# A change to a kernel

A Trainium2 kernel in raw Bass. Each change is traced through the code before it is run; then its result is given, and at the end why.

## The inputs

The reference program's inputs, by name, type and shape:

~~~text
x: float32 [1, 4096, 512]
ctx_1024: float32 [1, 3202, 512]
itok_BxS2_4_31999: int32 [1, 3202]
ctxb_2048x64: float32 [1, 3202, 64]
L0_xattn_A: float32 [64, 64]
L0_xattn_Bmat: float32 [512, 64]
L0_xattn_Cmat: float32 [64, 512]
L0_xattn_W_in: float32 [512, 512]
L0_xattn_b_in: float32 [512]
L0_xattn_W_qkv: float32 [1536, 512]
L0_xattn_b_qkv: float32 [1536]
L0_xattn_W_o: float32 [512, 512]
L0_xattn_b_o: float32 [512]
L0_xattn_W_prog: float32 [512, 64]
L0_xattn_b_prog: float32 [512]
L0_xattn_g1: float32 [512]
L0_xattn_beta1: float32 [512]
L0_xattn_g2: float32 [512]
L0_xattn_beta2: float32 [512]
~~~

## The kernel

This version passes the check below. Parts that the changes do not touch are left out, as marked.

~~~python
from contextlib import ExitStack
import concourse.bass as bass
from concourse import mybir
F32 = mybir.dt.float32
F32R = mybir.dt.float32r
I32 = mybir.dt.int32
ALU = mybir.AluOpType
ACT = mybir.ActivationFunctionType
AX_X = mybir.AxisListType.X
P = 128
T = 4096
KEYS = 3202
NT = -(-KEYS // P)
KPAD = NT * P
H = 512
FC = H // P
NH = 8
HD = H // NH
SD = 64
EPS = 1e-5
SCALE = HD ** -0.5
GT = 2
GW = GT * P
X_G = T // GW
C_G = KPAD // GW
NG = X_G + C_G
QB = 512
QT = QB // P
PAIRS = NH // 2
BLOCKS = T // QB
UNITS = BLOCKS * PAIRS
NJ = NT // 2
PAD_SCORE = -2.0 ** 100
TAIL = 6 * QB
TAIL_N = KEYS - TAIL
NM = 6 * QT + 2
M_BEFORE = [[], [0 + 1], [4], [6], [8], [10], [12], [14], [16], [18], [20], [22], []]
M_MID = [[], [2], [], [], [], [24], [25], [], [], [], [], [], []]
M_AFTER = [[0], [3], [5], [7], [9], [11], [13], [15], [17], [19], [21], [23], []]
M_ORDER = [m for j in range(NJ) for m in M_BEFORE[j] + M_MID[j] + M_AFTER[j]]
V_TILES = [11, 13, 15, 17, 19, 21, 23, 24, 25]
P_TILES = [t for t in range(NT) if t not in V_TILES]
PT_SLOTS = 4
LCH = 16
NCH = T // LCH
TOL2 = 2.0 ** -38
MOD_LO = 96
def wait(eng, sem, value):
    if value > 0:
        eng.wait_ge(sem, value)
def projected(n):
    return 4 * (n + 1) if n < X_G else 4 * X_G + 6 * (n + 1 - X_G)
def added_by(n):
    u, t = divmod(n, NT)
    tiles = V_TILES if t in V_TILES else P_TILES
    return t in V_TILES, len(tiles) * u + tiles.index(t) + 1
def build(nc, x, ctx, ctxb, w_qkv_t, w_o_t, w_in, bmat, w_prog_t, a_t, cmat, cols, bo_rows, b_prog, out):
    es = ExitStack()
    with es:
        base = -(-nc.sbuf_base // 32) * 32
        es.enter_context(nc.sbuf_tensor("arena", [P, 53200], F32))
        def at(name, shape, offset, dt=F32):
            return nc.alloc_sbuf_tensor_at(name, shape, dt, offset=base + 4 * offset)
        def sem(name):
            return es.enter_context(nc.semaphore(name))
        q_scratch = nc.dram_tensor("q_scratch", [BLOCKS, 2, PAIRS, P, QB], F32).ap()
        o_scratch = nc.dram_tensor("o_scratch", [BLOCKS, 2, PAIRS, P, QB], F32).ap()
        VV = PAIRS * 2 * KPAD
        RR = VV + NT * H
        kk = at("kk", [P, PAIRS, 2, KPAD], 0, F32R)
        v = at("v", [P, NT, H], VV)
        w3 = at("w3", [P, 3, FC, H], VV)
        win_sb = at("win_sb", [P, FC, H], VV + 12 * H)
        b_sb = at("b_sb", [P, FC, SD], VV + 16 * H)
        xs = (at("xs0", [P, GT, H], RR + 10240), at("xs1", [P, GT, H], VV + 24 * H))
        wkv = at("wkv", [P, 2, 2, FC, H], RR, F32R)
        n0 = at("n0", [P, 2, FC, GW], RR + 8192, F32R)
        def wq(lo):
            return kk[:, 0, lo, 0:FC * H].rearrange("p (c n) -> p c n", c=FC)
        def q_stage(slot, lo):
            return kk[:, 1 + slot, lo, 0:FC * GW].rearrange("p (c k) -> p c k", c=FC)
        def n_part(slot, lo):
            return kk[:, :, lo, TAIL:KPAD] if slot else n0[:, lo]
        qh = [at("qh0", [P, QB], RR + 11264, F32R)] + [at(f"qh{i}", [P, QB], RR + QB * (i - 1), F32R) for i in (1, 2, 3)]
        ql = [at(f"ql{i}", [P, QB], RR + 1536 + QB * i, F32R) for i in (0, 1)]
        sh = [at(f"sh{i}", [P, QB], RR + 2560 + QB * i, F32R) for i in (0, 1)]
        ost = at("ost", [P, 2, QB], RR + 3584, F32R)
        pt = at("pt", [P, PT_SLOTS, 2 * QB], RR + 4608)
        accv = at("accv", [P, 2 * QB], RR + 8704)
        accp = at("accp", [P, 2 * QB], RR + 9728)
        oraw = at("oraw", [P, QB], RR + 10752)
        mxp = at("mxp", [P, QT, HD + 1], RR + 11776)
        mx_part = at("mx_part", [P, QT, 2, 7], RR + 12040)
        rden = at("rden", [P, QB], RR + 12096)
        ones_row = at("ones_row", [P, P], RR + 12608, F32R)
        ident = at("ident", [P, P], RR + 12736)
        ones = at("ones", [P, HD], RR + 12864)
        w_u = at("w_u", [P, FC, SD], RR + 12928)
        col = at("col", [P, 8, FC], RR + 13184)
        small = at("small", [P, 48], RR + 13216)
        stats = small[:, 0:12].rearrange("p (t s) -> p t s", t=GT)
        mv = small[:, 12:16].rearrange("p (t s) -> p t s", t=GT)
        ve = small[:, 16:18]
        yi = small[:, 18:20].bitcast(I32)
        ya = small[:, 20:24].rearrange("p (s t) -> p s t", s=2)
        yb = small[:, 24:26]
        nmr = small[:, 26:30].rearrange("p (s t) -> p s t", s=2)
# ... lines 108 to 146 left out
        s_to = s_all[:, 1:T + 1].rearrange("p (c k) -> p k c", k=LCH)
        g1, be1, g2, be2, bq, bk, bv_, bin_ = (col[:, i, :] for i in range(8))
        ps = es.enter_context(nc.psum_tensor("ps", [P, 8, 512], F32))
        cols_loaded = sem("cols_loaded"); w_loaded = [sem("wq_loaded"), sem("wk_loaded"), sem("wv_loaded")]
        win_loaded = sem("win_loaded")
        consts = sem("consts"); ones_set = sem("ones_set")
        bias_mm = sem("bias_mm"); bias_ready = sem("bias_ready")
        wu_mm = sem("wu_mm"); wu_raw = sem("wu_raw"); cu_mm = sem("cu_mm"); wu_ready = sem("wu_ready")
        wq_hi = sem("wq_hi"); wq_lo = sem("wq_lo"); w_scaled = sem("w_scaled"); wkv_hi = sem("wkv_hi"); wkv_lo = sem("wkv_lo")
        xs_loaded = [sem("xs_loaded_0"), sem("xs_loaded_1")]
        ln_step = sem("ln_step"); ln_ready = sem("ln_ready"); normed = sem("normed"); turned = sem("turned")
        n_hi = sem("n_hi"); n_ready = sem("n_ready"); proj_done = sem("proj_done")
        q_hi = sem("q_hi"); q_ready = sem("q_ready"); q_stored = [sem("q_stored_0"), sem("q_stored_1")]
        v_ready = sem("v_ready"); k_hi = sem("k_hi"); k_ready = sem("k_ready")
        qh_loaded = [sem(f"qh_loaded_{i}") for i in range(4)]; ql_loaded = [sem(f"ql_loaded_{i}") for i in range(2)]
        max_done = sem("max_done"); max_taken = sem("max_taken"); max_ready = sem("max_ready")
        max_turned = sem("max_turned"); shift_ready = sem("shift_ready")
        scored = sem("scored"); exped = sem("exped"); pv_done = sem("pv_done")
        added_v = sem("added_v"); added_p = sem("added_p"); summed = sem("summed"); sum_spread = sem("sum_spread")
# ... lines 166 to 179 left out
        s_hi = sem("s_hi"); s_lo = sem("s_lo"); f_done = sem("f_done"); f_added = sem("f_added"); stored = sem("stored")
        block = es.enter_context(nc.Block())
        def halves(ap):
            return ap.rearrange("p (c k) -> p c k", c=2)
        def scan_halves():
            return ((h, slice(h * NCH // 2, (h + 1) * NCH // 2)) for h in (0, 1))
        @block.sync
        def _(sp):
            def load_xs(n):
                wait(sp, turned, 2 * (n - 1))
                src = x.rearrange("(g t p) f -> g p t f", p=P, t=GT)[n] if n < X_G \
                    else ctx.rearrange("(g t p) f -> g p t f", p=P, t=GT)[n - X_G]
                sp.dma_start(xs[n % 2][:, :, :], src).then_inc(xs_loaded[n % 2], 16)
            def store_q(n):
                sp.wait_ge(q_ready, FC * (n + 1))
                b, half = n // 2, n % 2
                for lo in (0, 1):
                    sp.dma_start(q_scratch[b, lo].rearrange("c p k -> p c k")[:, :, half * GW:(half + 1) * GW],
                                 q_stage(n % 2, lo).bitcast(F32)).then_inc(q_stored[n % 2], 16)
            def load_qh(w):
                b, p = divmod(w, PAIRS)
                sp.dma_start(qh[w % 4][:, :].bitcast(F32), q_scratch[b, 0, p]).then_inc(qh_loaded[w % 4], 16)
            def load_ql(w):
                b, p = divmod(w, PAIRS)
                sp.dma_start(ql[w % 2][:, :].bitcast(F32), q_scratch[b, 1, p]).then_inc(ql_loaded[w % 2], 16)
            sp.dma_start(col[:, :, :], cols).then_inc(cols_loaded, 16)
            load_xs(0)
            sp.dma_start(w3[:, 0], w_qkv_t[:, 0]).then_inc(w_loaded[0], 16)
            load_xs(1)
            sp.dma_start(b_sb[:, :, :], bmat).then_inc(win_loaded, 16)
            sp.dma_start(win_sb[:, :, :], w_in).then_inc(win_loaded, 16)
            sp.dma_start(w3[:, 1], w_qkv_t[:, 1]).then_inc(w_loaded[1], 16)
            sp.dma_start(w3[:, 2], w_qkv_t[:, 2]).then_inc(w_loaded[2], 16)
            for n in range(2, NG):
                load_xs(n)
                if n - 2 < X_G:
                    store_q(n - 2)
                if n == X_G + 4:
                    for half in (0, 1):
                        sp.wait_ge(q_stored[half], 32 * (X_G // 2))
                    load_qh(0)
            sp.wait_ge(proj_done, projected(NG - 1))
            load_ql(0)
            for w in (1, 2, 3):
                load_qh(w)
            def store_o(u):
                b, p = divmod(u, PAIRS)
                sp.wait_ge(o_lo, u + 1)
                sp.dma_start(o_scratch[b].rearrange("l c p k -> c p l k")[p], ost[:, :, :].bitcast(F32)).then_inc(o_stored, 16)
            def load_og(d):
                for lo in (0, 1):
                    src = o_scratch[d // 2, lo].rearrange("c p k -> p c k")[:, :, (d % 2) * GW:(d % 2 + 1) * GW]
                    sp.dma_start(og[:, d % 2, lo].bitcast(F32), src).then_inc(og_loaded[d % 2], 16)
            def load_x2(d):
                sp.dma_start(xb[:, d % 2], x.rearrange("(g t p) f -> g p t f", p=P, t=GT)[d])\
                    .then_inc(x2_loaded[d % 2], 16)
            for u in range(UNITS):
                wait(sp, scored, NT * u)
                if u + 1 < UNITS:
                    load_ql(u + 1)
# ... lines 240 to 257 left out
            for half in (0, 1):
                sp.dma_start(at_sb[:, half * SD:(half + 1) * SD], a_t).then_inc(mod_loaded, 16)
            store_o(UNITS - 1)
            sp.wait_ge(o_stored, 16 * UNITS)
# ... lines 262 to 272 left out
        def _(pool):
            nc.gpsimd.memset(ident[:, :], 0.0).then_inc(consts, 1)
            pool.wait_ge(consts, 1)
            nc.gpsimd.affine_select(out=ident[:, :], in_=ident[:, :], compare_op=ALU.not_equal, fill=1.0,
                                    base=0, pattern=[[-1, P]], channel_multiplier=1).then_inc(consts, 1)
            nc.gpsimd.memset(ones[:, :], 1.0)
            nc.gpsimd.memset(mxp[:, :, :], 0.0)
            nc.gpsimd.memset(pad[:, :], PAD_SCORE)
            nc.gpsimd.memset(ones_row[:, :].bitcast(F32), 0.0).then_inc(ones_set, 1)
            pool.wait_ge(ones_set, 1)
            nc.gpsimd.memset(pad[0:KEYS - (NT - 1) * P, :], 0.0)
            nc.gpsimd.memset(ones_row[0:1, :].bitcast(F32), 1.0)
            nc.gpsimd.memset(ones_row[HD:HD + 1, :].bitcast(F32), 1.0).then_inc(ones_set, 1)
            pool.wait_ge(ones_set, 2)
            for w in (1, 2):
                pool.wait_ge(bias_mm, w + 1)
                for c in range(FC):
                    nc.gpsimd.tensor_scalar(w3[:, w, c], w3[:, w, c], g1[:, c:c + 1], None, ALU.mult)\
                        .then_inc(w_scaled, 1)
                for c in range(FC):
                    pool.wait_ge(wkv_hi, FC * (w - 1) + (c + 1))
                    nc.gpsimd.tensor_tensor(wkv[:, w - 1, 1, c], w3[:, w, c], wkv[:, w - 1, 0, c].bitcast(F32),
                                            ALU.subtract).then_inc(wkv_lo, 1)
            pool.wait_ge(proj_done, projected(NG - 1))
            for slot in (0, 1):
                ins = nc.gpsimd.memset(sh[slot][:, :].bitcast(F32), 0.0)
            ins.then_inc(ones_set, 1)
            def add_tile(u, t):
                n = NT * u + t
                pool.wait_ge(exped, n + 1)
                if t == P_TILES[0]:
                    wait(pool, summed, u)
                    nc.gpsimd.tensor_copy(accp[:, :], pt[:, n % PT_SLOTS]).then_inc(added_p, 1)
                else:
                    pool.wait_ge(added_p, added_by(n)[1] - 1)
                    nc.gpsimd.tensor_tensor(accp[:, :], accp[:, :], pt[:, n % PT_SLOTS], ALU.add).then_inc(added_p, 1)
            def low_o(u):
                pool.wait_ge(o_hi, u + 1)
                nc.gpsimd.tensor_tensor(ost[:, 1], oraw[:, :], ost[:, 0].bitcast(F32), ALU.subtract).then_inc(o_lo, 1)
            for u in range(UNITS):
                for t in P_TILES:
                    add_tile(u, t)
                    if t == 16 and u > 0:
                        low_o(u - 1)
            low_o(UNITS - 1)
            pool.wait_ge(bo_ready, 1)
            for d in range(X_G):
                pool.wait_ge(x2_loaded[d % 2], 16 * (d // 2 + 1))
                for t in range(GT):
                    ins = nc.gpsimd.tensor_tensor(xb[:, d % 2, t], xb[:, d % 2, t], bo[:, :], ALU.add)
                ins.then_inc(xb_ready, 1)
            for d in range(X_G):
                pool.wait_ge(s_hi, d + 1)
                nc.gpsimd.tensor_tensor(s1[SD:2 * SD, d % 2], s_all[:, d * GW + 1:(d + 1) * GW + 1],
                                        s1[0:SD, d % 2].bitcast(F32), ALU.subtract).then_inc(s_lo, 1)
        @block.scalar
        def _(act):
            def norm(n):
                act.wait_ge(ln_ready, n + 1)
                for t in range(GT):
                    ins = nc.scalar.activation(xs[n % 2][:, t], xs[n % 2][:, t], ACT.Identity,
                                               bias=nmr[:, n % 2, t:t + 1], scale=ya[:, n % 2, t:t + 1])
                ins.then_inc(normed, 1)
            def high_n(n):
                if n > 1:
                    act.wait_ge(proj_done, projected(n - 2))
                for k in (0, 1):
                    act.wait_ge(turned, 2 * n + (k + 1))
                    nc.scalar.activation(n_part(n % 2, 0)[:, 2 * k:2 * k + 2], halves(ps[:, k, :]), ACT.Copy)\
                        .then_inc(n_hi, 1)
            def high_q(n):
                wait(act, q_stored[n % 2], 32 * (n // 2))
                if n == 0:
                    act.wait_ge(bias_ready, 1)
                for c in range(FC):
                    act.wait_ge(proj_done, projected(n - 1) + (c + 1))
                    nc.scalar.activation(q_stage(n % 2, 0)[:, c], ps[:, 2 + c, 0:GW], ACT.Identity,
                                         bias=bqkv[:, 0, c:c + 1]).then_inc(q_hi, 1)
            def take_v(g, t):
                act.wait_ge(proj_done, projected(X_G + g - 1) + (1, 4)[t])
                nc.scalar.activation(v[:, GT * g + t], ps[:, 7, :], ACT.Copy).then_inc(v_ready, 1)
            def high_k(g, c):
                act.wait_ge(proj_done, projected(X_G + g - 1) + (2, 3, 5, 6)[c])
                nc.scalar.activation(kk[:, c, 0, g * GW:(g + 1) * GW], ps[:, 2 + c % 3, 0:GW], ACT.Identity,
                                     bias=bqkv[:, 1, c:c + 1]).then_inc(k_hi, 1)
            act.wait_ge(cols_loaded, 16)
            act.wait_ge(w_loaded[0], 16)
            for c in range(FC):
                nc.scalar.activation(wq(0)[:, c], w3[:, 0, c], ACT.Identity, scale=g1[:, c:c + 1]).then_inc(wq_hi, 1)
            norm(0)
            norm(1)
            high_n(0)
            for n in range(NG):
                if n + 2 < NG:
                    norm(n + 2)
                if n + 1 < NG:
                    high_n(n + 1)
                if n < X_G:
                    high_q(n)
                    if 5 <= n < 13:
                        w, c = divmod(n - 5, FC)
                        act.wait_ge(w_scaled, n - 4)
                        nc.scalar.activation(wkv[:, w, 0, c], w3[:, w + 1, c], ACT.Copy).then_inc(wkv_hi, 1)
                else:
                    g = n - X_G
                    if g == 0:
                        act.wait_ge(bias_ready, 2)
                        act.wait_ge(wkv_lo, 2 * FC)
                    take_v(g, 0)
                    high_k(g, 0)
                    high_k(g, 1)
                    take_v(g, 1)
                    high_k(g, 2)
                    high_k(g, 3)
            def shift(w):
                act.wait_ge(max_turned, w + 1)
                if w == 0:
                    act.wait_ge(ones_set, 3)
                nc.scalar.activation(sh[w % 2][0:HD + 1, :], ps[0:HD + 1, 7, :], ACT.Copy, scale=-1.0)\
                    .then_inc(shift_ready, 1)
            def exp_tile(u, t):
                n = NT * u + t
                act.wait_ge(scored, n + 1)
                if n >= PT_SLOTS:
                    act.wait_ge(pv_done, n - PT_SLOTS + 1)
                    by_v, count = added_by(n - PT_SLOTS)
                    act.wait_ge(added_v if by_v else added_p, count)
                b = 2 * (t % 2)
                src = ps[:, b:b + 2, :].rearrange("p a k -> p (a k)")
# ... lines 402 to 404 left out
                else:
                    nc.scalar.activation(pt[:, n % PT_SLOTS], src, ACT.Exp, scale=SCALE).then_inc(exped, 1)
            def take_o(u):
                act.wait_ge(pv_done, NT * (u + 1))
                wait(act, o_lo, u)
                nc.scalar.activation(oraw[:, :], ps[:, 6, :], ACT.Copy).then_inc(o_taken, 1)
            def high_o(u):
                act.wait_ge(o_scaled, u + 1)
                wait(act, o_stored, 16 * u)
                nc.scalar.activation(ost[:, 0], oraw[:, :], ACT.Copy).then_inc(o_hi, 1)
            shift(0)
# ... lines 416 to 431 left out
            def norm2(d):
                act.wait_ge(ln2_ready, d + 1)
                wait(act, n2_turned, 2 * d)
                for t in range(GT):
                    ins = nc.scalar.activation(xn[:, t], x1[:, GT * d + t], ACT.Identity,
                                               bias=nmr[:, d % 2, t:t + 1], scale=ya[:, d % 2, t:t + 1])
                ins.then_inc(normed2, 1)
            def take_n2(d):
                wait(act, u_done, d - 1)
                for k in (0, 1):
                    act.wait_ge(n2_turned, 2 * d + (k + 1))
                    nc.scalar.activation(nt[:, d % 2, 2 * k:2 * k + 2], halves(ps[:, 4 + k, :]), ACT.Copy)\
                        .then_inc(n2t_ready, 1)
            def take_u(d):
                act.wait_ge(u_done, d + 1)
                nc.scalar.activation(u_all[:, d * GW:(d + 1) * GW], ps[0:SD, 6, 0:GW], ACT.Identity,
                                     bias=cu[:, 0:1]).then_inc(u_ready, 1)
            for d in range(X_G):
                norm2(d)
# ... lines 451 to 471 left out
            for d in range(X_G):
                wait(act, f_done, GT * (d - 1))
                src = s_all[:, d * GW + 1:(d + 1) * GW + 1]
                nc.scalar.activation(s1[0:SD, d % 2], src, ACT.Copy)
                nc.scalar.activation(s2[0:SD, d % 2], src, ACT.Copy).then_inc(s_hi, 1)
        @block.vector
        def _(dve):
            steps = [0]
            def link(ins):
                steps[0] += 1
                ins.then_inc(ln_step, 1)
                dve.wait_ge(ln_step, steps[0])
            def layernorm(slot, src, done):
                for t in range(GT):
                    ins = nc.vector.bn_stats(stats[:, t, :], src(t))
                link(ins)
                for t in range(GT):
                    ins = nc.vector.bn_aggr(mv[:, t, :], stats[:, t, :])
                link(ins)
                link(nc.vector.tensor_scalar(ve[:, :], mv[:, :, 1], EPS, None, ALU.add))
                link(nc.vector.tensor_scalar(yi[:, :], ve[:, :].bitcast(I32), 1, None, ALU.logical_shift_right))
                y = ya[:, slot, :]
                link(nc.vector.tensor_scalar(y.bitcast(I32), yi[:, :], -1, 0x5F3759DF, ALU.mult, ALU.add))
                for _ in range(3):
                    link(nc.vector.tensor_tensor(yb[:, :], y, y, ALU.mult))
                    link(nc.vector.scalar_tensor_tensor(out=yb[:, :], in0=yb[:, :], scalar=-0.5,
                                                        in1=ve[:, :], op0=ALU.mult, op1=ALU.mult))
                    link(nc.vector.scalar_tensor_tensor(out=y, in0=yb[:, :], scalar=1.5,
                                                        in1=y, op0=ALU.add, op1=ALU.mult))
                nc.vector.scalar_tensor_tensor(out=nmr[:, slot, :], in0=mv[:, :, 0], scalar=-1.0, in1=y,
                                               op0=ALU.mult, op1=ALU.mult).then_inc(done, 1)
            def norm_stats(n):
                dve.wait_ge(xs_loaded[n % 2], 16 * (n // 2 + 1))
                wait(dve, normed, n - 1)
                layernorm(n % 2, lambda t: xs[n % 2][:, t], ln_ready)
            def low_n(n):
                for k in (0, 1):
                    dve.wait_ge(n_hi, 2 * n + (k + 1))
                    nc.vector.tensor_tensor(n_part(n % 2, 1)[:, 2 * k:2 * k + 2], halves(ps[:, k, :]),
                                            n_part(n % 2, 0)[:, 2 * k:2 * k + 2].bitcast(F32),
                                            ALU.subtract).then_inc(n_ready, 1)
            def low_q(n):
                for c in range(FC):
                    dve.wait_ge(q_hi, FC * n + (c + 1))
                    nc.vector.scalar_tensor_tensor(out=q_stage(n % 2, 1)[:, c], in0=ps[:, 2 + c, 0:GW],
                                                   scalar=bqkv[:, 0, c:c + 1],
                                                   in1=q_stage(n % 2, 0)[:, c].bitcast(F32),
                                                   op0=ALU.add, op1=ALU.subtract).then_inc(q_ready, 1)
            def low_k(g):
                for c in range(FC):
                    dve.wait_ge(k_hi, FC * g + (c + 1))
                    nc.vector.scalar_tensor_tensor(out=kk[:, c, 1, g * GW:(g + 1) * GW], in0=ps[:, 2 + c % 3, 0:GW],
                                                   scalar=bqkv[:, 1, c:c + 1],
                                                   in1=kk[:, c, 0, g * GW:(g + 1) * GW].bitcast(F32),
                                                   op0=ALU.add, op1=ALU.subtract).then_inc(k_ready, 1)
            def take_max(w, m, i):
                dve.wait_ge(max_done, NM * w + (i + 1))
                src = ps[:, 5:7, :] if w == 0 else ps[:, 4:6, :]
                if m < NM - 2:
                    nc.vector.tensor_reduce(mx_part[:, m % QT, :, m // QT], src, AX_X, ALU.max).then_inc(max_taken, 1)
                else:
                    a = 2 * (m - (NM - 2))
                    nc.vector.tensor_reduce(mx_part[:, a:a + 2, :, 6].rearrange("p q h -> p h q"),
                                            src[:, :, 0:2 * TAIL_N].rearrange("p h (q k) -> p h q k", q=2),
                                            AX_X, ALU.max).then_inc(max_taken, 1)
            def row_max(w):
                dve.wait_ge(max_taken, NM * (w + 1))
                wait(dve, max_turned, w)
                nc.vector.tensor_reduce(mxp[:, :, 0:HD + 1:HD], mx_part[:, :, :, :], AX_X, ALU.max).then_inc(max_ready, 1)
            dve.wait_ge(cols_loaded, 16)
            norm_stats(0)
            for c in range(FC):
                dve.wait_ge(wq_hi, c + 1)
                nc.vector.scalar_tensor_tensor(out=wq(1)[:, c], in0=w3[:, 0, c], scalar=g1[:, c:c + 1],
                                               in1=wq(0)[:, c].bitcast(F32), op0=ALU.mult, op1=ALU.subtract)\
                    .then_inc(wq_lo, 1)
            dve.wait_ge(bias_mm, 1)
            nc.vector.tensor_tensor(bqkv[:, 0], ps[:, 7, 0:FC], bq, ALU.add).then_inc(bias_ready, 1)
            norm_stats(1)
            low_n(0)
            for n in range(NG):
                if n + 2 < NG:
                    norm_stats(n + 2)
                if n + 1 < NG:
                    low_n(n + 1)
                if n < X_G:
                    low_q(n)
                    if n == 2:
                        dve.wait_ge(wu_mm, 1)
                        nc.vector.tensor_copy(w_u[:, :, :].rearrange("p c s -> p (c s)"), ps[:, 6, 0:FC * SD])\
                            .then_inc(wu_raw, 1)
                    if n == 4:
                        dve.wait_ge(cu_mm, 1)
                        nc.vector.tensor_copy(cu[:, :], ps[0:SD, 6, 0:1])
                        nc.vector.tensor_tensor(w_u[:, :, :], w_u[:, :, :],
                                                g2.rearrange("p (c o) -> p c o", o=1).to_broadcast([P, FC, SD]),
                                                ALU.mult).then_inc(wu_ready, 1)
                    if n == 5:
                        dve.wait_ge(bias_mm, 3)
                        nc.vector.tensor_tensor(bqkv[:, 1:3], ps[:, 7, FC:3 * FC].rearrange("p (w c) -> p w c", w=2),
                                                col[:, 5:7, :], ALU.add).then_inc(bias_ready, 1)
                else:
                    g = n - X_G
# ... lines 575 to 582 left out
            def add_tile(u, t):
                n = NT * u + t
                dve.wait_ge(exped, n + 1)
                if t == V_TILES[0]:
                    wait(dve, sum_spread, u)
                    nc.vector.tensor_copy(accv[:, :], pt[:, n % PT_SLOTS]).then_inc(added_v, 1)
                else:
                    dve.wait_ge(added_v, added_by(n)[1] - 1)
                    nc.vector.tensor_tensor(accv[:, :], accv[:, :], pt[:, n % PT_SLOTS], ALU.add).then_inc(added_v, 1)
            def total(u):
                dve.wait_ge(added_v, len(V_TILES) * (u + 1))
                dve.wait_ge(added_p, len(P_TILES) * (u + 1))
                nc.vector.tensor_tensor(accv[:, :], accv[:, :], accp[:, :], ALU.add).then_inc(summed, 1)
            def invert(u, i):
                dve.wait_ge(sum_spread, u + 1)
                c = slice(i * P, (i + 1) * P)
                nc.vector.reciprocal(rden[:, c], ps[:, 7, c]).then_inc(rden_ready, 1)
            def scale_o(u):
                dve.wait_ge(rden_ready, 4 * (u + 1))
                dve.wait_ge(o_taken, u + 1)
                nc.vector.tensor_tensor(oraw[:, :], oraw[:, :], rden[:, :], ALU.mult).then_inc(o_scaled, 1)
            def low_wo():
                dve.wait_ge(wo_hi, FC)
                for c in range(FC):
                    ins = nc.vector.tensor_tensor(wo_hl[:, 1, c], wo_raw[:, c], wo_hl[:, 0, c].bitcast(F32), ALU.subtract)
                ins.then_inc(wo_lo, 1)
            for u in range(UNITS):
                for j in range(NJ):
# ... lines 611 to 631 left out
                    if u == UNITS - 1 and j == NJ - 1:
                        low_wo()
                        dve.wait_ge(bo_mm, 1)
                        dve.wait_ge(bo_loaded, 16)
                        nc.vector.tensor_tensor(bo[:, :], ps[:, 4, :], bo[:, :], ALU.add).then_inc(bo_ready, 1)
            add_tile(UNITS - 1, 25)
            total(UNITS - 1)
# ... lines 639 to 641 left out
            def project(d):
                dve.wait_ge(xb_ready, d + 1)
                for t in range(GT):
                    dve.wait_ge(y_done, GT * d + (t + 1))
                    nc.vector.tensor_tensor(x1[:, GT * d + t, :], ps[:, 2 + t, :], xb[:, d % 2, t], ALU.add)\
                        .then_inc(x1_ready, 1)
                dve.wait_ge(x1_ready, GT * (d + 1))
                wait(dve, normed2, d - 1)
                layernorm(d % 2, lambda t: x1[:, GT * d + t, :], ln2_ready)
            for d in range(X_G):
                project(d)
                if d == 0:
# ... lines 654 to 661 left out
                    dve.wait_ge(mod_mm, 1)
                    nc.vector.tensor_tensor(c_aug[SD:SD + 1, :], ps[0:1, 7, :], bp[:, :], ALU.add).then_inc(mod_ready, 1)
                if d == 2:
                    dve.wait_ge(c_hi, 1)
# ... lines 666 to 671 left out
            for k in range(LCH):
                for h, c in scan_halves():
                    dve.wait_ge(silu_done, 2 * k + (h + 1))
                    nc.vector.tensor_tensor(st[:, 1 - k % 2, c], sg[:, c], u_steps[:, k, c], ALU.add).then_inc(st_ready, 1)
            dve.wait_ge(st_ready, 2 * (LCH + 1))
            nc.vector.tensor_copy(end1, st[:, 0]).then_inc(cmp_step, 1)
# ... lines 678 to 681 left out
            for k in range(LCH):
                for h, c in scan_halves():
                    dve.wait_ge(silu_done, 2 * (LCH + k) + (h + 1))
                    nc.vector.tensor_tensor(s_to[:, k, c], sg[:, c], u_steps[:, k, c], ALU.add).then_inc(st_ready, 1)
            dve.wait_ge(st_ready, 2 * (2 * LCH + 2))
            ends = s_to[:, LCH - 1, :]
            nc.vector.tensor_tensor(diff, ends, end1, ALU.subtract).then_inc(cmp_step, 1)
            dve.wait_ge(cmp_step, 2)
            nc.vector.tensor_tensor(sq[:, 0], diff, diff, ALU.mult)
            nc.vector.tensor_tensor(sq[:, 1], ends, ends, ALU.mult).then_inc(cmp_step, 1)
            dve.wait_ge(sums_done, 1)
            nc.vector.tensor_copy(e_row, ps[0:1, 3, 0:NCH]).then_inc(cmp_step, 1)
            dve.wait_ge(cmp_step, 4)
            nc.vector.scalar_tensor_tensor(out=lhs_row, in0=e_row, scalar=-TOL2, in1=ps[0:1, 2, 0:NCH],
                                           op0=ALU.mult, op1=ALU.add).then_inc(cmp_step, 1)
            dve.wait_ge(cmp_step, 5)
            nc.vector.tensor_scalar(ok_row, lhs_row, 0.0, None, ALU.is_le).then_inc(cmp_step, 1)
            dve.wait_ge(cmp_step, 6)
            nc.vector.tensor_reduce(flag_f[:, 0:1], ok_row, AX_X, ALU.min).then_inc(cmp_step, 1)
# ... lines 701 to 704 left out
            with dve.If(good == 0):
                with dve.Fori(0, T) as n:
                    dve.wait_ge(seq_silu, n + 1)
                    nc.vector.tensor_tensor(s_all[:, bass.ds(n + 1, 1)], sg[:, 0:1], u_all[:, bass.ds(n, 1)],
                                            ALU.add).then_inc(seq_st, 1)
                dve.wait_ge(seq_st, T)
            for d in range(X_G):
                for t in range(GT):
                    dve.wait_ge(f_done, GT * d + (t + 1))
                    nc.vector.tensor_tensor(x1[:, GT * d + t, :], ps[:, 4 + 2 * (d % 2) + t, :],
                                            x1[:, GT * d + t, :], ALU.add).then_inc(f_added, 1)
        @block.tensor
        def _(pe):
            mm = nc.tensor.matmul
            PASSES = [(k, a, b) for k in range(FC) for a, b in ((0, 0), (0, 1), (1, 0))]
            def turn(n):
                pe.wait_ge(normed, n + 1)
                wait(pe, n_ready, 2 * n)
                for c in range(FC):
                    for t in range(GT):
                        ins = nc.tensor.transpose(ps[:, c // 2, (c % 2) * GW + t * P:(c % 2) * GW + (t + 1) * P],
                                                  xs[n % 2][:, t, c * P:(c + 1) * P], ident[:, :])
                    if c % 2:
                        ins.then_inc(turned, 1)
            def bias(w):
                pe.wait_ge(w_loaded[w], 16)
                for m in range(FC):
                    for k in range(FC):
                        ins = mm(ps[:, 7, FC * w + m:FC * w + m + 1], w3[:, w, k, m * P:(m + 1) * P], be1[:, k:k + 1],
                                 start=(k == 0), stop=(k == FC - 1))
                ins.then_inc(bias_mm, 1)
            def project_q(n):
                pe.wait_ge(n_ready, 2 * (n + 1))
                for c in range(FC):
                    wait(pe, q_ready, FC * (n - 1) + (c + 1))
                    for i, (k, a, b) in enumerate(PASSES):
                        ins = mm(ps[:, 2 + c, 0:GW], wq(a)[:, k, c * P:(c + 1) * P], n_part(n % 2, b)[:, k],
                                 start=(i == 0), stop=(i == len(PASSES) - 1))
                    ins.then_inc(proj_done, 1)
            def project_v(n, t):
                g = n - X_G
                wait(pe, v_ready, GT * g + t)
                for i, (k, a, b) in enumerate(PASSES):
                    ins = mm(ps[:, 7, :], n_part(n % 2, a)[:, k, t * P:(t + 1) * P], wkv[:, 1, b, k],
                             start=(i == 0), stop=(i == len(PASSES) - 1))
                ins.then_inc(proj_done, 1)
            def project_k(n, c):
                g = n - X_G
                if g == 0 and c < 3:
                    pe.wait_ge(q_ready, FC * (X_G - 1) + (c + 1))
                wait(pe, k_ready, FC * g + 1 if c == 3 else FC * (g - 1) + (4, 2, 3)[c])
                for i, (k, a, b) in enumerate(PASSES):
                    ins = mm(ps[:, 2 + c % 3, 0:GW], wkv[:, 0, a, k, c * P:(c + 1) * P], n_part(n % 2, b)[:, k],
                             start=(i == 0), stop=(i == len(PASSES) - 1))
                ins.then_inc(proj_done, 1)
            def maxima(w, m, i):
                wait(pe, max_taken, NM * w + i)
                if i == 0:
                    pe.wait_ge(qh_loaded[w % 4], 16 * (w // 4 + 1))
# ... lines 764 to 777 left out
            def turn_max(w):
                pe.wait_ge(max_ready, w + 1)
                wait(pe, rden_ready, 4 * (w - 1))
                for q in range(QT):
                    ins = nc.tensor.transpose(ps[0:HD + 1, 7, q * P:(q + 1) * P], mxp[:, q, :], ident[:, :])
                ins.then_inc(max_turned, 1)
# ... lines 784 to 787 left out
            for n in range(NG):
# ... lines 789 to 812 left out
                else:
# ... lines 814 to 822 left out
                    if g >= 2:
                        wait(pe, k_ready, FC * (2 * ((g - 2) // 2) + 1) + 1)
                        maxima(0, 2 * (g - 2), 2 * (g - 2))
                    project_v(n, 1)
# ... lines 827 to 838 left out
            def scores(u, t):
                n, p = NT * u + t, u % PAIRS
                if t == 0:
                    pe.wait_ge(shift_ready, u + 1)
                    pe.wait_ge(qh_loaded[u % 4], 16 * (u // 4 + 1))
                    pe.wait_ge(ql_loaded[u % 2], 16 * (u // 2 + 1))
                wait(pe, exped, n - 1)
                b, key = 2 * (t % 2), slice(t * P, (t + 1) * P)
                rows = (slice(0, HD), slice(HD, 2 * HD))
# ... lines 848 to 856 left out
            def pv(u, t):
                n, p = NT * u + t, u % PAIRS
                if t == 0:
                    wait(pe, o_taken, u)
                pe.wait_ge(exped, n + 1)
                for h in (0, 1):
                    f = P * p + HD * h
                    ins = mm(ps[HD * h:HD * (h + 1), 6, :], v[:, t, f:f + HD], pt[:, n % PT_SLOTS, h * QB:(h + 1) * QB],
                             start=(t == 0), stop=(t == NT - 1))
                ins.then_inc(pv_done, 1)
            def spread_sum(u):
                pe.wait_ge(summed, u + 1)
                if u + 1 < UNITS:
                    pe.wait_ge(shift_ready, u + 2)
                for h in (0, 1):
                    ins = mm(ps[HD * h:HD * (h + 1), 7, :], ones[:, :], accv[:, h * QB:(h + 1) * QB], start=True, stop=True)
                ins.then_inc(sum_spread, 1)
            def bias_o():
                pe.wait_ge(bvb_ready, 1)
                pe.wait_ge(wo_loaded, 16)
                pe.wait_ge(max_taken, NM * UNITS)
                for k in range(FC):
                    ins = mm(ps[:, 4, :], bvb[:, k, :], wo_raw[:, k, :], start=(k == 0), stop=(k == FC - 1))
                ins.then_inc(bo_mm, 1)
# ... lines 881 to 909 left out
            def project(d, t):
                pe.wait_ge(og_loaded[d % 2], 32 * (d // 2 + 1))
                wait(pe, x1_ready, GT * (d - 1) + (t + 1))
                rows = slice(t * P, (t + 1) * P)
                for i, (k, a, b) in enumerate(PASSES):
                    ins = mm(ps[:, 2 + t, :], og[:, d % 2, a, k, rows], wo_hl[:, b, k],
                             start=(i == 0), stop=(i == len(PASSES) - 1))
                ins.then_inc(y_done, 1)
            def turn2(d):
                pe.wait_ge(normed2, d + 1)
                wait(pe, n2t_ready, 2 * d)
                for c in range(FC):
                    for t in range(GT):
                        ins = nc.tensor.transpose(ps[:, 4 + c // 2, (c % 2) * GW + t * P:(c % 2) * GW + (t + 1) * P],
                                                  xn[:, t, c * P:(c + 1) * P], ident[:, :])
                    if c % 2:
                        ins.then_inc(n2_turned, 1)
            def finish(d):
                pe.wait_ge(n2t_ready, 2 * (d + 1))
                wait(pe, u_ready, d)
                for k in range(FC):
                    ins = mm(ps[0:SD, 6, 0:GW], w_u[:, k, :], nt[:, d % 2, k, :], start=(k == 0), stop=(k == FC - 1))
                ins.then_inc(u_done, 1)
# ... lines 933 to 979 left out
def kernel(**inputs):
# ... lines 981 to 984 left out
    def column(a):
        return a.reshape(FC, P).T
    def padded(a):
        return np.concatenate([a, np.zeros((KPAD - KEYS, a.shape[1]), a.dtype)], axis=0)
# ... lines 989 to 1007 left out
    args = [nc.dram_tensor(k, list(a.shape), mybir.dt.from_np(a.dtype), kind="ExternalInput").ap()
            for k, a in arrays.items()]
    out = nc.dram_tensor("out", [T, H], F32, kind="ExternalOutput").ap()
# ... lines 1011 to 1014 left out
~~~

## The check

Each version is built for the chip and then run in the instruction-level simulator with its race detector on. The run must end, and the outputs must be finite and agree with the reference within bounds. A version can fail by a data race, a semaphore race, a deadlock, NaN or inf, wrong values, a read of memory that it has not written, or a refusal by the build. The simulator fills memory that was never written with NaN and refuses most reads of bytes that still belong to an earlier tile.

## Change 1, to the kernel above

~~~diff
--- before.py
+++ after.py
@@ -24,6 +24,7 @@
 X_G = T // GW
 C_G = KPAD // GW
 NG = X_G + C_G
+X_SLOTS = 8
 QB = 512
 QT = QB // P
 PAIRS = NH // 2
@@ -50,6 +51,12 @@
         eng.wait_ge(sem, value)
 def projected(n):
     return 4 * (n + 1) if n < X_G else 4 * X_G + 6 * (n + 1 - X_G)
+def x_slot(n):
+    return n % X_SLOTS if n < NG - 1 else (NG - 1 - 4) % X_SLOTS
+def x_before(n):
+    return n - X_SLOTS if n < NG - 1 else n - 4
+def x_turn(n):
+    return sum(x_slot(m) == x_slot(n) for m in range(n + 1))
 def added_by(n):
     u, t = divmod(n, NT)
     tiles = V_TILES if t in V_TILES else P_TILES
@@ -72,9 +79,14 @@
         w3 = at("w3", [P, 3, FC, H], VV)
         win_sb = at("win_sb", [P, FC, H], VV + 12 * H)
         b_sb = at("b_sb", [P, FC, SD], VV + 16 * H)
-        xs = (at("xs0", [P, GT, H], RR + 10240), at("xs1", [P, GT, H], VV + 24 * H))
+        x_slots = [at("xs0", [P, GT, H], RR + 10240)] \
+            + [at(f"xs{i}", [P, GT, H], VV + (18 + 2 * i) * H) for i in (1, 2, 3)] \
+            + [at(f"xs{i}", [P, GT, H], (i + 2) * KPAD - 1280) for i in (4, 5)] \
+            + [at(f"xs{i}", [P, GT, H], (i - 2) * KPAD - 1280) for i in (6, 7)]
         wkv = at("wkv", [P, 2, 2, FC, H], RR, F32R)
         n0 = at("n0", [P, 2, FC, GW], RR + 8192, F32R)
+        def xs(n):
+            return x_slots[x_slot(n)]
         def wq(lo):
             return kk[:, 0, lo, 0:FC * H].rearrange("p (c n) -> p c n", c=FC)
         def q_stage(slot, lo):
@@ -91,6 +103,14 @@
         oraw = at("oraw", [P, QB], RR + 10752)
         mxp = at("mxp", [P, QT, HD + 1], RR + 11776)
         mx_part = at("mx_part", [P, QT, 2, 7], RR + 12040)
+        lnb = at("lnb", [P, 64], RR + 12096)
+        stats1 = lnb[:, 0:24].rearrange("p (t s) -> p t s", t=2 * GT)
+        mv1 = lnb[:, 24:32].rearrange("p (t s) -> p t s", t=2 * GT)
+        ve1 = lnb[:, 32:36]
+        yi1 = lnb[:, 36:40].bitcast(I32)
+        yb1 = lnb[:, 40:44]
+        ya1 = lnb[:, 44:52].rearrange("p (s t) -> p s t", s=2)
+        nmr1 = lnb[:, 52:60].rearrange("p (s t) -> p s t", s=2)
         rden = at("rden", [P, QB], RR + 12096)
         ones_row = at("ones_row", [P, P], RR + 12608, F32R)
         ident = at("ident", [P, P], RR + 12736)
@@ -153,7 +173,7 @@
         bias_mm = sem("bias_mm"); bias_ready = sem("bias_ready")
         wu_mm = sem("wu_mm"); wu_raw = sem("wu_raw"); cu_mm = sem("cu_mm"); wu_ready = sem("wu_ready")
         wq_hi = sem("wq_hi"); wq_lo = sem("wq_lo"); w_scaled = sem("w_scaled"); wkv_hi = sem("wkv_hi"); wkv_lo = sem("wkv_lo")
-        xs_loaded = [sem("xs_loaded_0"), sem("xs_loaded_1")]
+        xs_loaded = [sem(f"xs_loaded_{i}") for i in range(X_SLOTS)]
         ln_step = sem("ln_step"); ln_ready = sem("ln_ready"); normed = sem("normed"); turned = sem("turned")
         n_hi = sem("n_hi"); n_ready = sem("n_ready"); proj_done = sem("proj_done")
         q_hi = sem("q_hi"); q_ready = sem("q_ready"); q_stored = [sem("q_stored_0"), sem("q_stored_1")]
@@ -186,10 +206,10 @@
         @block.sync
         def _(sp):
             def load_xs(n):
-                wait(sp, turned, 2 * (n - 1))
+                wait(sp, turned, 2 * (x_before(n) + 1))
                 src = x.rearrange("(g t p) f -> g p t f", p=P, t=GT)[n] if n < X_G \
                     else ctx.rearrange("(g t p) f -> g p t f", p=P, t=GT)[n - X_G]
-                sp.dma_start(xs[n % 2][:, :, :], src).then_inc(xs_loaded[n % 2], 16)
+                sp.dma_start(xs(n)[:, :, :], src).then_inc(xs_loaded[x_slot(n)], 16)
             def store_q(n):
                 sp.wait_ge(q_ready, FC * (n + 1))
                 b, half = n // 2, n % 2
@@ -205,16 +225,21 @@
             sp.dma_start(col[:, :, :], cols).then_inc(cols_loaded, 16)
             load_xs(0)
             sp.dma_start(w3[:, 0], w_qkv_t[:, 0]).then_inc(w_loaded[0], 16)
-            load_xs(1)
+            for n in (1, 2, 3):
+                load_xs(n)
             sp.dma_start(b_sb[:, :, :], bmat).then_inc(win_loaded, 16)
             sp.dma_start(win_sb[:, :, :], w_in).then_inc(win_loaded, 16)
+            for n in (4, 5):
+                load_xs(n)
             sp.dma_start(w3[:, 1], w_qkv_t[:, 1]).then_inc(w_loaded[1], 16)
             sp.dma_start(w3[:, 2], w_qkv_t[:, 2]).then_inc(w_loaded[2], 16)
-            for n in range(2, NG):
+            for n in (6, 7):
                 load_xs(n)
-                if n - 2 < X_G:
-                    store_q(n - 2)
-                if n == X_G + 4:
+            for n in range(X_SLOTS, NG):
+                load_xs(n)
+                if 0 <= n - X_SLOTS - 1 < X_G:
+                    store_q(n - X_SLOTS - 1)
+                if n == X_SLOTS + X_G + 1:
                     for half in (0, 1):
                         sp.wait_ge(q_stored[half], 32 * (X_G // 2))
                     load_qh(0)
@@ -330,8 +355,9 @@
             def norm(n):
                 act.wait_ge(ln_ready, n + 1)
                 for t in range(GT):
-                    ins = nc.scalar.activation(xs[n % 2][:, t], xs[n % 2][:, t], ACT.Identity,
-                                               bias=nmr[:, n % 2, t:t + 1], scale=ya[:, n % 2, t:t + 1])
+                    ins = nc.scalar.activation(xs(n)[:, t], xs(n)[:, t], ACT.Identity,
+                                               bias=nmr1[:, n // 2 % 2, n % 2 * GT + t:n % 2 * GT + t + 1],
+                                               scale=ya1[:, n // 2 % 2, n % 2 * GT + t:n % 2 * GT + t + 1])
                 ins.then_inc(normed, 1)
             def high_n(n):
                 if n > 1:
@@ -355,18 +381,18 @@
                 act.wait_ge(proj_done, projected(X_G + g - 1) + (2, 3, 5, 6)[c])
                 nc.scalar.activation(kk[:, c, 0, g * GW:(g + 1) * GW], ps[:, 2 + c % 3, 0:GW], ACT.Identity,
                                      bias=bqkv[:, 1, c:c + 1]).then_inc(k_hi, 1)
+            norm(0)
             act.wait_ge(cols_loaded, 16)
             act.wait_ge(w_loaded[0], 16)
             for c in range(FC):
                 nc.scalar.activation(wq(0)[:, c], w3[:, 0, c], ACT.Identity, scale=g1[:, c:c + 1]).then_inc(wq_hi, 1)
-            norm(0)
+            high_n(0)
             norm(1)
-            high_n(0)
             for n in range(NG):
+                if n + 1 < NG:
+                    high_n(n + 1)
                 if n + 2 < NG:
                     norm(n + 2)
-                if n + 1 < NG:
-                    high_n(n + 1)
                 if n < X_G:
                     high_q(n)
                     if 5 <= n < 13:
@@ -380,6 +406,9 @@
                         act.wait_ge(wkv_lo, 2 * FC)
                     take_v(g, 0)
                     high_k(g, 0)
+                    if g == 0:
+                        for half in (0, 1):
+                            act.wait_ge(q_stored[half], 32 * (X_G // 2))
                     high_k(g, 1)
                     take_v(g, 1)
                     high_k(g, 2)
@@ -481,6 +510,34 @@
                 steps[0] += 1
                 ins.then_inc(ln_step, 1)
                 dve.wait_ge(ln_step, steps[0])
+            def inverse_root(mv_, ve_, yi_, yb_, y, mean_rows, out, done, count):
+                link(nc.vector.tensor_scalar(ve_, mv_, EPS, None, ALU.add))
+                link(nc.vector.tensor_scalar(yi_, ve_.bitcast(I32), 1, None, ALU.logical_shift_right))
+                link(nc.vector.tensor_scalar(y.bitcast(I32), yi_, -1, 0x5F3759DF, ALU.mult, ALU.add))
+                for _ in range(3):
+                    link(nc.vector.tensor_tensor(yb_, y, y, ALU.mult))
+                    link(nc.vector.scalar_tensor_tensor(out=yb_, in0=yb_, scalar=-0.5,
+                                                        in1=ve_, op0=ALU.mult, op1=ALU.mult))
+                    link(nc.vector.scalar_tensor_tensor(out=y, in0=yb_, scalar=1.5,
+                                                        in1=y, op0=ALU.add, op1=ALU.mult))
+                nc.vector.scalar_tensor_tensor(out=out, in0=mean_rows, scalar=-1.0, in1=y,
+                                               op0=ALU.mult, op1=ALU.mult).then_inc(done, count)
+            def norm_stats(n, last):
+                a = n % 2 * GT
+                dve.wait_ge(xs_loaded[x_slot(n)], 16 * x_turn(n))
+                for t in range(GT):
+                    ins = nc.vector.bn_stats(stats1[:, a + t, :], xs(n)[:, t])
+                if last:
+                    link(ins)
+            def norm_scale(first, last):
+                a, b = first % 2 * GT, last % 2 * GT + GT
+                wait(dve, normed, first // 2 * 2 - 2)
+                for t in range(a, b):
+                    ins = nc.vector.bn_aggr(mv1[:, t, :], stats1[:, t, :])
+                link(ins)
+                slot = first // 2 % 2
+                inverse_root(mv1[:, a:b, 1], ve1[:, a:b], yi1[:, a:b], yb1[:, a:b], ya1[:, slot, a:b],
+                             mv1[:, a:b, 0], nmr1[:, slot, a:b], ln_ready, last + 1 - first)
             def layernorm(slot, src, done):
                 for t in range(GT):
                     ins = nc.vector.bn_stats(stats[:, t, :], src(t))
@@ -488,22 +545,8 @@
                 for t in range(GT):
                     ins = nc.vector.bn_aggr(mv[:, t, :], stats[:, t, :])
                 link(ins)
-                link(nc.vector.tensor_scalar(ve[:, :], mv[:, :, 1], EPS, None, ALU.add))
-                link(nc.vector.tensor_scalar(yi[:, :], ve[:, :].bitcast(I32), 1, None, ALU.logical_shift_right))
-                y = ya[:, slot, :]
-                link(nc.vector.tensor_scalar(y.bitcast(I32), yi[:, :], -1, 0x5F3759DF, ALU.mult, ALU.add))
-                for _ in range(3):
-                    link(nc.vector.tensor_tensor(yb[:, :], y, y, ALU.mult))
-                    link(nc.vector.scalar_tensor_tensor(out=yb[:, :], in0=yb[:, :], scalar=-0.5,
-                                                        in1=ve[:, :], op0=ALU.mult, op1=ALU.mult))
-                    link(nc.vector.scalar_tensor_tensor(out=y, in0=yb[:, :], scalar=1.5,
-                                                        in1=y, op0=ALU.add, op1=ALU.mult))
-                nc.vector.scalar_tensor_tensor(out=nmr[:, slot, :], in0=mv[:, :, 0], scalar=-1.0, in1=y,
-                                               op0=ALU.mult, op1=ALU.mult).then_inc(done, 1)
-            def norm_stats(n):
-                dve.wait_ge(xs_loaded[n % 2], 16 * (n // 2 + 1))
-                wait(dve, normed, n - 1)
-                layernorm(n % 2, lambda t: xs[n % 2][:, t], ln_ready)
+                inverse_root(mv[:, :, 1], ve[:, :], yi[:, :], yb[:, :], ya[:, slot, :],
+                             mv[:, :, 0], nmr[:, slot, :], done, 1)
             def low_n(n):
                 for k in (0, 1):
                     dve.wait_ge(n_hi, 2 * n + (k + 1))
@@ -539,7 +582,8 @@
                 wait(dve, max_turned, w)
                 nc.vector.tensor_reduce(mxp[:, :, 0:HD + 1:HD], mx_part[:, :, :, :], AX_X, ALU.max).then_inc(max_ready, 1)
             dve.wait_ge(cols_loaded, 16)
-            norm_stats(0)
+            norm_stats(0, True)
+            norm_scale(0, 0)
             for c in range(FC):
                 dve.wait_ge(wq_hi, c + 1)
                 nc.vector.scalar_tensor_tensor(out=wq(1)[:, c], in0=w3[:, 0, c], scalar=g1[:, c:c + 1],
@@ -547,13 +591,21 @@
                     .then_inc(wq_lo, 1)
             dve.wait_ge(bias_mm, 1)
             nc.vector.tensor_tensor(bqkv[:, 0], ps[:, 7, 0:FC], bq, ALU.add).then_inc(bias_ready, 1)
-            norm_stats(1)
             low_n(0)
+            norm_stats(1, True)
+            norm_scale(1, 1)
+            norm_stats(2, False)
+            norm_stats(3, True)
+            norm_scale(2, 3)
             for n in range(NG):
-                if n + 2 < NG:
-                    norm_stats(n + 2)
                 if n + 1 < NG:
                     low_n(n + 1)
+                if n % 2 == 0:
+                    for i in (n + 4, n + 5):
+                        if i < NG:
+                            norm_stats(i, i == n + 5 or i == NG - 1)
+                elif n + 3 < NG:
+                    norm_scale(n + 3, min(n + 4, NG - 1))
                 if n < X_G:
                     low_q(n)
                     if n == 2:
@@ -723,7 +775,7 @@
                 for c in range(FC):
                     for t in range(GT):
                         ins = nc.tensor.transpose(ps[:, c // 2, (c % 2) * GW + t * P:(c % 2) * GW + (t + 1) * P],
-                                                  xs[n % 2][:, t, c * P:(c + 1) * P], ident[:, :])
+                                                  xs(n)[:, t, c * P:(c + 1) * P], ident[:, :])
                     if c % 2:
                         ins.then_inc(turned, 1)
             def bias(w):
~~~

### Trace

1. Hunks in order.
- Constants `X_SLOTS`, `x_slot`, `x_before`, `x_turn`.
- Input ring: `xs0`..`xs7` replace two slots; new accessor `xs(n)`.
- `lnb`: 64 words at RR+12096, under `rden`, split into `stats1`, `mv1`, `ve1`, `yi1`, `yb1`, `ya1`, `nmr1`.
- `xs_loaded`: 8 semaphores.
- SP: `load_xs` wait, slot and semaphore; load order; `store_q(n - 9)`; `load_qh(0)` at n=25.
- ACT: `norm` operands; `high_n` before `norm`; `q_stored` waits at g=0.
- DVE: `inverse_root`, `norm_stats`, `norm_scale`, loop order.
- PE: `turn` reads `xs(n)`.

2. Constants: NT=26, KPAD=3328, X_G=16, C_G=13, NG=29, VV=26624, RR=39936. `x_slot(28)` = 24%8 = 0, so slot 0 serves n=0,8,16,24,28 and slots 1, 2, 3 end with n=25, 26, 27; slots 4..7 end with n=20..23.

3. Addresses of the ring. `xs0` is RR+10240..11264, between `n0` (ends RR+10240) and `qh0` (starts RR+11264). `xs1`,`xs2`,`xs3` are VV+20H, 22H, 24H, each 2H long, up to VV+26H = RR. `w3` ends at 12H, `win_sb` at 16H, `b_sb` at 16.5H: no overlap. `xs4` is 18688..19712, `kk` row (2,1) columns 2048..3072; `xs5` is 22016..23040, row (3,0) same columns; `xs6` 12032..13056, row (1,1); `xs7` 15360..16384, row (2,0). `wq` uses columns 0..2048, `q_stage` 0..1024, `n_part(1)` 3072..3328. All are disjoint. Lines 108 to 146 are left out, so further aliases there cannot be judged.

4. Do key writes reach live slots? `high_k(g, c)` writes columns 256g on; column 2048 is g=8, n=24. It waits `proj_done` of n=24, which PE raises after `turn(23)`; matmuls start and complete in program order by the Trainium skill's TensorE page. Slots 4..7 are dead by then. Had n=28 kept slot 4 it would have collided, and `x_slot` moves it to slot 0.

5. Do value writes reach live slots? `take_v` tiles 20,21 (g=10, n=26) cover `xs1`, last used by n=25. Tiles 22,23 (n=27) cover `xs2`, last n=26. Tiles 24,25 (n=28) cover `xs3`, last n=27. Each write waits on a projection issued after the transposes of the previous group, and the earlier ACT and DVE accesses precede those transposes through `normed` and `ln_ready`.

6. Ring waits. `load_xs(7)`: x_before=-1, no wait. `load_xs(8)`: `turned` 2. `load_xs(20)`: 26, i.e. `turn(12)`. `load_xs(28)`: x_before=24, `turned` 50. `x_turn(28)`=5, so DVE waits 80; `x_turn(27)`=4, 64. A slot never has two loads in flight, as each waits on the turn that follows the earlier load.

7. `lnb`: 24+8+4+4+4+8+8 = 60 of 64 words. `mx_part` ends at RR+12096 exactly, so `take_max` during projection leaves it alone; `mxp` ends at 12036. `rden` is first written by `invert(0, ...)`, after `sum_spread`, long after `norm(28)`. Reads of `ya1` and `nmr1` name `n // 2 % 2` and column `n % 2 * 2 + t`; the writer uses `first // 2 % 2` and a:b. First trips: (0,0) writes slot 0 columns 0:2; (1,1) slot 0 columns 2:4; (2,3) slot 1 columns 0:4. Last: (28,28) slot 0 columns 0:2, matching `norm(28)`.

8. Can `norm_scale` overwrite scales still being read? first=4 waits `normed` 2, covering norms 0 and 1 in slot 0. first=6 waits 4, first=28 waits 26. (1,1) takes columns that `norm(0)` does not read. No overwrite.

9. Same-engine order on DVE. `norm_stats(2, False)` has no link, but `norm_stats(3, True)` links the later instruction on a strict-FIFO queue. At even n, stats n+4 are unlinked and n+5 linked; at n=24, i=28 is linked by `i == NG - 1`. The next `norm_scale` then reads waited bytes. Statistics for 4,5 overwrite those of 2,3 only after the linked `bn_aggr`. Every value within `inverse_root` is linked before its next use. The unlinked final instruction reads `mv1`; the next `bn_aggr` comes after another link.

10. Count of `ln_ready`: 1+1, then 2 for each pair (2,3)..(26,27), thirteen pairs, 26, and 1 for 28: 29. `norm(2)` waits 3 and meets 4. The increment of 2 comes from a Vector instruction. The Trainium skill's overview lists "compute semaphores by 1" beside the DMA rule of 16, so this is an unusual form. The printed code has no other compute increment above 1. The wait tolerates the jump; whether the builder objects is the open risk.

11. Deadlock between ACT and DVE. ACT iteration n now runs `high_n(n+1)` then `norm(n+2)`. `turn(n+2)` already needs `n_ready` 2(n+2), hence `high_n(n+1)`, so nothing before `high_n(n+1)` can need `norm(n+2)`. DVE supplies (4,5) in iteration 1, before ACT needs 4 in iteration 2; (28) in iteration 25, needed in 26. `norm_scale(n+3, ...)` waits `normed` n+1, which ACT raised in iteration n-2. Prologue: DVE `low_n(0)` before `norm_stats(1)` needs only `turn(0)`, fed by `norm(0)`. `turn(1)` waits `n_ready` 2, and `low_n(0)` followed the `bias_mm` wait before the change too.

12. Deadlock through SP. DVE iteration n needs load n+5, behind `turn(n-3)` and `store_q(n-5)`, both earlier. At n=24 load 28 needs `turn(24)`, which precedes the `low_n(25)` that DVE has passed. `high_q(n)` needs `store_q(n-2)`, issued at SP trip n+7 after `turn(n-1)`; satisfied. Stores run n=9..24, covering 0..15. `load_qh(0)` sits behind `turn(17)` and full `q_stored` (256 each); first use is `maxima(0, 0, 0)` at n=18. That closes too; part of `maxima` is left out.

13. Delayed stores: can `high_k` clobber staged q? `high_k(0, 0)` writes row (0,0), formerly `wq`, whose reads finished by `proj_done`. `high_k(0, 1)` writes row (1,0) columns 0:256, the `q_stage(0, 0)` bytes. The new `act.wait_ge(q_stored[half], 32 * (X_G // 2))` stands between them, and `low_k` follows through `k_hi`. Store 15 needs only `turn(16)` and `low_q(15)`, so this wait cannot cycle.

14. Weighing: no fault was found in printed lines. Residual risks are the increment of 2 and unseen aliases. The riskiest access is `high_k(0, 1)` over staged q, closed by the added `q_stored` wait; next is n=28's load, closed by `turned` 50. The forecast is a pass.

Verdict before the run: it passes the check (chance of passing: 84 in 100).

### Result

The version passed the check. It also gave the right result on a Trainium2 chip.

## Why change 1 passed

A near version failed with a data race:

~~~text
RaceCondition: Single-core race (core 0)
WRITE(kk_49) without proper synchronization with prior op READ(kk_49) that updates q_stored_0 to 240, but this WRITE only waited on q_stored_0 >= 224. The prior op is SDMA packets on HWDGE queue of SP (qSPDynamicHW) engines 0,1,2,3,4,5,6,7,8,9,10,11,12,13,14,15 (#58 on engine 0).
Prior Instruction I-203 :  SP DMACopy wait:S[q_ready]>=60 out=[dt.float32@q_scratch_set+3670016:[[512, 128], [65536, 4], [1, 256]]] in=[dt.float32@kk_49_set+6656:[[26624, 128], [256, 4], [1, 256]]] queue=qSPDynamicHW mode=Copy oob_is_err=True cce_op=AluOpType.bypass single_packet=False ant_dge_precooked=True  update:S[q_stored_0]+=16
[cut]
~~~

From that version to this one:

~~~diff
--- before.py
+++ after.py
@@ -407,4 +407,7 @@
                     take_v(g, 0)
                     high_k(g, 0)
+                    if g == 0:
+                        for half in (0, 1):
+                            act.wait_ge(q_stored[half], 32 * (X_G // 2))
                     high_k(g, 1)
                     take_v(g, 1)
~~~

Eight input slots let loads run ahead, so `store_q(14)` moves from SP trip 16 to trip 23 (`store_q(n - X_SLOTS - 1)`). The source of its high half, `q_stage(0, 0)`, is `kk` row (1,0), columns 0 to 1023; columns 0 to 255 of them are also the target of `high_k(0, 1)`.

Before the change, `store_q(14)` and `store_q(15)` preceded `load_xs(18)` on one queue, and ACT ran `norm(18)` before any key write. Both kinds of DMA put 128 partitions outermost. The Trainium skill's DMA page says that, within one queue of one SDMA engine, a later descriptor's completion means the earlier one has finished reading. Now `load_xs(18)` precedes both stores, so that cover is gone.

The added `act.wait_ge(q_stored[half], 32 * (X_G // 2))` demands 256 on both semaphores before `high_k(0, 1)`.

Without it, the near version raced. I-203 waits `q_ready` 60 and reads offset 6656 = 2 × 3328; its destination 3670016 = 7 × 524288 is block 7, so it is the high half of `store_q(14)`, bringing `q_stored_0` to 240. The writer had waited only for 224, which is `high_q(14)`'s 32 × 7. The message cuts the writer; it is likely `high_k(0, 1)`. The deciding rule: the overwrite must be ordered after the increment to 240, which the message names, or after the completion of a later DMA on that queue, both with 128 partitions outermost.

The trace in hindsight. The forecast was right. Step 13 decided it: it set the staged q bytes against `high_k(0, 1)` and named the added wait; step 14 ranked it the riskiest access. The trace did not say what had protected those bytes before. The pass settles step 10's doubt about the `ln_ready` increment of 2: the build accepted it, and the chip run was right. It also leaves no sign of the unseen aliases feared in step 3. Steps 4, 5, 11 and 12 rest partly on the left-out PE loop for the place of `turn` among the projections.

To carry over. When deeper prefetch moves stores behind later loads on a DMA queue, find each overwrite of a store's source that was covered only by a later load's completion, and check that it now waits for the store's own full count, or for a load that still follows the store on that queue, both with 128 partitions outermost.
